# A change to a kernel

A Trainium2 kernel in Tile for eight cores. Each change is traced through the code before it is run; then its result is given, and at the end why.

## The inputs

From the reference program:

~~~python
kernel_name = 'mk_rec_standalone_d1_rec_eca47e'
def setup_float32(seed: int = 0):
    np.random.seed(seed)
    _w = jnp.asarray
    def _rec_inputs():
        import jax
        import jax.numpy as jnp
        _rk = jax.random.key(0)
        r_x = -0.000520686 + 1.00062 * jax.random.normal(jax.random.fold_in(_rk, 1), (4096, 32, 16), jnp.float32)
        return r_x
    r_x = _rec_inputs()
    def _L0_rec_setup():
        import jax, jax.numpy as jnp
        import numpy as np
        EPS = 1e-05
        ROWS, FIELDS, EMB = (4096, 32, 16)
        def _batchnorm(h, gamma, beta):
            mean = jnp.mean(h, axis=(0, 2), keepdims=True)
            var = jnp.var(h, axis=(0, 2), keepdims=True)
            return (h - mean) * jax.lax.rsqrt(var + EPS) * gamma[None, :, None] + beta[None, :, None]
        def _cin_layer(out, x, W, b, gamma, beta):
            r, _, e = x.shape
            h = jnp.einsum('rne,rfe->rnfe', out, x).reshape(r, -1, e)
            h = jnp.einsum('rce,oc->roe', h, W) + b[None, :, None]
            return _batchnorm(h, gamma, beta)
        key = jax.random.key(0)
        k = jax.random.split(key, 5)
        x = jax.random.normal(k[0], (ROWS, FIELDS, EMB), dtype=jnp.float32)
        W1 = jax.random.normal(k[1], (128, 1024), dtype=jnp.float32) * (1.0 / np.sqrt(1024))
        b1 = jax.random.normal(k[2], (128,), dtype=jnp.float32) * 0.01
        W2 = jax.random.normal(k[3], (128, 2048), dtype=jnp.float32) * (1.0 / np.sqrt(2048))
        b2 = jax.random.normal(k[4], (128,), dtype=jnp.float32) * 0.01
        g1 = jnp.ones((128,), jnp.float32)
        beta1 = jnp.zeros((128,), jnp.float32)
        g2 = jnp.ones((128,), jnp.float32)
        beta2 = jnp.zeros((128,), jnp.float32)
        return {'x': x, 'W1': W1, 'b1': b1, 'g1': g1, 'beta1': beta1, 'W2': W2, 'b2': b2, 'g2': g2, 'beta2': beta2}
    _L0_rec_all = _L0_rec_setup()
    _L0_rec_in = {k: v for k, v in _L0_rec_all.items() if k in ('W1', 'b1', 'g1', 'beta1', 'W2', 'b2', 'g2', 'beta2', )}
    del _L0_rec_all
    return {
        "r_x": r_x,
        "L0_rec_W1": _L0_rec_in["W1"],
        "L0_rec_b1": _L0_rec_in["b1"],
        "L0_rec_g1": _L0_rec_in["g1"],
        "L0_rec_beta1": _L0_rec_in["beta1"],
        "L0_rec_W2": _L0_rec_in["W2"],
        "L0_rec_b2": _L0_rec_in["b2"],
        "L0_rec_g2": _L0_rec_in["g2"],
        "L0_rec_beta2": _L0_rec_in["beta2"],
    }
def setup_inputs():
    return {k: jnp.asarray(v).astype(jnp.bfloat16) for k, v in setup_float32(0).items()}
~~~

## The kernel

This version passes the check below.

~~~python
from concourse import mybir
import concourse.bass as bass
MARKS = (0, 1, 2, 3, 8, 12, 16)
GROUPS = [(0, 1, 3), (0, 4, 3), (1, 4, 3), (2, 4, 3), (4, 5, 1), (3, 4, 3)]
POOL_GROUP = 5
ALL = [list(range(8))]
EPS = 1e-5
NTOK = 65536.0
def input_shard_spec():
    return {"r_x": (("core_a", "core_b", "hbm"), None, None)}
def kernel(tc, ins, outs):
    nc = tc.nc
    bf, f32 = mybir.dt.bfloat16, mybir.dt.float32
    A = mybir.ActivationFunctionType
    O = mybir.AluOpType
    X = mybir.AxisListType.X
    E = mybir.EngineType
    x, out = ins["r_x"], outs[0]
    diffs = set([0])
    for i, j, n in GROUPS:
        for k in range(n):
            d = (MARKS[j + k] - MARKS[i]) % 32
            diffs.add(min(d, 32 - d))
    assert diffs == set(range(17))
    with (
        tc.sbuf_pool(name="cst", bufs=1) as cp,
        tc.sbuf_pool(name="wrk", bufs=1) as wp,
        tc.tile_pool(name="dr", bufs=1, space=bass.MemoryType.DRAM) as dp,
        tc.psum_pool(name="ps", bufs=1) as pp,
        tc.manual_schedule(engines={E.PE, E.DVE, E.Activation, E.Pool, E.SP}),
    ):
        early = tc.sbuf_pool(name="early", bufs=1)
        ep = early.__enter__()
        cnt = [0]
        def psum(shape, dtype, bank):
            cnt[0] += 1
            return pp.tile(shape, dtype, name=f"ps{cnt[0]}", offset=2048 * bank)
        def p1_tile():
            return ep.tile([128, 3, 512], bf, name="p1", tag="p1", bufs=7)
        def psq_tile():
            return ep.tile([128, 1, 512], bf, name="psq", tag="psq", bufs=2)
        spare = {"p1": [p1_tile()], "psq": [psq_tile()]}
        wz = ep.tile([128, 512], bf, name="wz")
        nc.vector.memset(wz[:], 0.0)
        def keep_warm(n, bank):
            pz = psum([128, 512], f32, bank)
            for _ in range(n):
                nc.tensor.matmul(pz[:], lhsT=wz[:, 0:128], rhs=wz[:], start=True, stop=True)
        xs = ep.tile([128, 4, 32, 16], bf, name="xs")
        xv = x.rearrange("(p a) f e -> p a (f e)", a=4)
        w1 = ep.tile([128, 1024], bf, name="w1")
        w2 = ep.tile([128, 2048], bf, name="w2")
        nc.sync.dma_start(out=xs[:, 0].rearrange("p f e -> p (f e)"), in_=xv[:, 0])
        nc.scalar.dma_start(out=xs[:, 1].rearrange("p f e -> p (f e)"), in_=xv[:, 1])
        nc.scalar.dma_start(out=w1[:], in_=ins["L0_rec_W1"][:, :])
        nc.scalar.dma_start(out=w2[:], in_=ins["L0_rec_W2"][:, :])
        nc.sync.dma_start(out=xs[:, 2:4].rearrange("p a f e -> p a (f e)"), in_=xv[:, 2:4])
        warm = cp.tile([128, 1], f32, name="warm")
        nc.vector.memset(warm[:], 1.0)
        nc.scalar.activation(out=warm[:], in_=warm[:], func=A.Sqrt)
        ident = cp.tile([128, 128], bf, name="ident")
        nc.gpsimd.memset(ident[:], 1.0)
        nc.gpsimd.affine_select(out=ident[:], in_=ident[:], compare_op=O.is_equal, fill=0.0, base=0,
                                pattern=[[-1, 128]], channel_multiplier=1)
        perm = ep.tile([128, 6, 4, 32], bf, name="perm")
        idq = ident[:].rearrange("p (q f) -> p q f", q=4)
        for n_, m in enumerate(MARKS[1:]):
            nc.vector.tensor_copy(out=perm[:, n_, :, 0 : 32 - m], in_=idq[:, :, m:32])
            nc.vector.tensor_copy(out=perm[:, n_, :, 32 - m : 32], in_=idq[:, :, 0:m])
        gb_raw = cp.tile([128, 4], bf, name="gb_raw")
        e16 = cp.tile([64, 128], f32, name="e16")
        nc.gpsimd.memset(e16[:], 0.0)
        for i in range(4):
            nc.gpsimd.affine_select(out=e16[:], in_=e16[:], compare_op=O.not_equal, fill=1.0, base=-16 * i,
                                    pattern=[[-1, 16], [0, 8]], channel_multiplier=1)
        mask4 = cp.tile([64, 4], f32, name="mask4")
        nc.gpsimd.memset(mask4[:], 1.0)
        nc.gpsimd.affine_select(out=mask4[:], in_=mask4[:], compare_op=O.is_ge, fill=0.0, base=0,
                                pattern=[[-16, 4]], channel_multiplier=1)
        nc.gpsimd.affine_select(out=mask4[:], in_=mask4[:], compare_op=O.is_ge, fill=0.0, base=15,
                                pattern=[[16, 4]], channel_multiplier=-1)
        m1 = cp.tile([8, 128], bf, name="m1")
        nc.gpsimd.memset(m1[:], 1.0)
        nc.gpsimd.affine_select(out=m1[:], in_=m1[:], compare_op=O.is_equal, fill=0.0, base=0,
                                pattern=[[0, 16], [1, 8]], channel_multiplier=-1)
        m2 = cp.tile([8, 4, 8, 4], bf, name="m2")
        nc.gpsimd.memset(m2[:], 0.0)
        for j in range(4):
            nc.gpsimd.memset(m2[:, j, :, j], -1.0 / NTOK)
        nc.gpsimd.affine_select(out=m2[:], in_=m2[:], compare_op=O.is_equal, fill=0.0, base=0,
                                pattern=[[0, 4], [1, 8], [0, 4]], channel_multiplier=-1)
        we = ep.tile([128, 48, 48], bf, name="we")
        w1v = w1[:].rearrange("o (u v) -> o u v", u=32)
        def wdiag(u0, v0):
            return bass.AP(we.tensor, 48 * u0 + v0, [list(we.ap[0]), [49, 32]])
        wslot, pairs = {}, [None] * 17
        n0 = 1
        for g, (i, j, n) in enumerate(GROUPS):
            for k in range(n):
                half = (MARKS[j + k] - MARKS[i]) % 32 == 16
                wslot[g, k] = 16 if half else n0
                pairs[wslot[g, k]] = (MARKS[i], MARKS[j + k])
                n0 += not half
        pairs[0] = (0, 0)
        wsum = ep.tile([128, 16, 32], bf, name="wsum")
        def weight_sums(g, eng):
            i, j, n = GROUPS[g]
            n -= (g, n - 1) in wslot and wslot[g, n - 1] == 16
            u, v, dv = MARKS[i], MARKS[j], MARKS[j + 1] - MARKS[j] if n > 1 else 1
            a, b = wdiag(u, v), wdiag(v, u)
            a = bass.AP(a.tensor, a.offset, [a.ap[0], [dv, n], [49, 32]])
            b = bass.AP(b.tensor, b.offset, [b.ap[0], [48 * dv, n], [49, 32]])
            eng.tensor_tensor(out=wsum[:, wslot[g, 0] : wslot[g, 0] + n], in0=a, in1=b, op=O.add)
        rt = [ep.tile([128, 6, 512], bf, name=f"rt{a}") for a in range(4)]
        xt = cp.tile([128, 4, 512], bf, name="xt")
        w1t = ep.tile([128, 17, 128], bf, name="w1t")
        def xpose(dst, a):
            for k in range(4):
                for q in range(4):
                    nc.tensor.transpose(dst[32 * q : 32 * q + 32, 128 * k : 128 * k + 128], xs[:, a, :, 4 * k + q], ident[:])
        def rotmm(a, n, bank):
            t = psum([128, 512], f32, bank)
            nc.tensor.matmul(t[:], lhsT=perm[:, n].rearrange("p q f -> p (q f)"), rhs=xt[:, a], start=True, stop=True)
            return rt[a][:, n], t[:]
        xd1 = [None] + [dp.tile([4, 64, 512], bf, name=f"xd1_{a}") for a in range(1, 4)]
        xd2 = [dp.tile([32, 4, 512], bf, name=f"xd2_{a}") for a in range(4)]
        def spread(a):
            for h in range(2):
                nc.sync.dma_start(out=xd1[a][:, 32 * h : 32 * h + 32], in_=xt[:, a])
        def rotate(a):
            nc.sync.dma_start(out=rt[a][:, 0:3], in_=bass.AP(xd1[a].tensor, 512, [[64 * 512, 4], [512, 32], [1, 1536]]))
            for m in (4, 5, 6):
                nc.sync.dma_start(out=rt[a][:, m - 1], in_=xd1[a][:, MARKS[m] : MARKS[m] + 32])
        def write2(a):
            if a < 3:
                nc.sync.dma_start(out=xd2[a][:].rearrange("f q t -> q f t"), in_=xt[:, a])
                return
            for g in range(2):
                nc.sync.dma_start(out=xd2[a][:].rearrange("f q t -> f (q t)").rearrange("f (g q t) -> g q f t", g=2, q=4)[g],
                                  in_=xt[:, a, 256 * g : 256 * g + 256])
        psq0 = ep.tile([128, 1, 512], bf, name="psq0")
        keep_warm(5, 5)
        px = [psum([128, 1024], bf, b) for b in (7, 6)]
        xpose(px[0][:, 0:512], 0)
        nc.vector.tensor_copy(out=xt[:, 0], in_=px[0][:, 0:512])
        nc.vector.tensor_copy(out=we[:, 0:32, 0:32], in_=w1v)
        xpose(px[1][:, 0:512], 1)
        nc.vector.tensor_copy(out=xt[:, 1], in_=px[1][:, 0:512])
        rots = [rotmm(0, n, n) for n in range(4)]
        for n in range(3):
            nc.scalar.copy(out=rots[n][0], in_=rots[n][1])
        nc.vector.tensor_copy(out=we[:, 0:32, 32:48], in_=we[:, 0:32, 0:16])
        nc.vector.tensor_copy(out=we[:, 32:48], in_=we[:, 0:16])
        for g in range(6):
            weight_sums(g, nc.vector if g < 2 else nc.gpsimd)
        xpose(px[1][:, 512:1024], 2)
        nc.vector.tensor_copy(out=xt[:, 2], in_=px[1][:, 512:1024])
        spread(1)
        spread(2)
        rotate(1)
        rotate(2)
        rots.append(rotmm(0, 4, 0))
        rots.append(rotmm(0, 5, 1))
        nc.scalar.copy(out=rots[3][0], in_=rots[3][1])
        nc.vector.tensor_copy(out=rots[5][0], in_=rots[5][1])
        nc.scalar.copy(out=rots[4][0], in_=rots[4][1])
        def rest_of_x():
            xpose(px[0][:, 512:1024], 3)
            nc.scalar.copy(out=xt[:, 3], in_=px[0][:, 512:1024])
            spread(3)
            write2(0)
            for k, nm in enumerate(("g1", "beta1", "g2", "beta2")):
                nc.sync.dma_start(out=gb_raw[:, k : k + 1], in_=ins["L0_rec_" + nm][:].unsqueeze(1))
            rotate(3)
        def xsrc(a, j):
            s = xd2[a][:].rearrange("(f j) q t -> j f q t", j=4)[j]
            return s.rearrange("f q t -> f (q t)").unsqueeze(0).to_broadcast([16, 8, 2048])
        def weights(b):
            pw = psum([128, 4, 128], bf, (4, 5, 6, 4)[b])
            for d in range(4 * b, 4 * b + 4):
                for q in range(4):
                    nc.tensor.transpose(pw[32 * q : 32 * q + 32, d % 4], wsum[:, d] if d else wdiag(0, 0), ident[:])
            nc.scalar.copy(out=w1t[:, 4 * b : 4 * b + 4], in_=pw[:])
        weights(0)
        nc.scalar.activation(out=psq0[:, 0], in_=xt[:, 0], func=A.Square)
        weights(1)
        pw = psum([128, 128], bf, 2)
        for q in range(4):
            nc.tensor.transpose(pw[32 * q : 32 * q + 32], wdiag(*pairs[16]), ident[:])
        nc.scalar.copy(out=w1t[:, 16], in_=pw[:])
        stp = [[cp.tile([128, (11, 16)[l]], f32, name=f"stp{l}{k}") for k in range(2)] for l in range(2)]
        sdt = [cp.tile([128, 6], f32, name=f"sdt{k}") for k in range(2)]
        for l in range(2):
            nc.gpsimd.memset(stp[l][0][:], 0.0)
            nc.gpsimd.memset(stp[l][1][:], 0.0)
            nc.gpsimd.memset(stp[l][1][:, (10, 15)[l] : (11, 16)[l]], EPS / 8.0)
            nc.gpsimd.memset(sdt[l][:], 0.0)
        nc.gpsimd.memset(sdt[1][64:128, 4:5], EPS / 8.0)
        dup = cp.tile([128, 64], bf, name="dup")
        gb = cp.tile([128, 4], f32, name="gb")
        bn = cp.tile([128, 2], f32, name="bn")
        b16 = cp.tile([128, 2], f32, name="b16")
        bm = cp.tile([64, 4], f32, name="bm")
        def pool_consts():
            nc.gpsimd.tensor_tensor(out=dup[:], in0=ident[:, 0:64], in1=ident[:, 64:128], op=O.add)
            nc.gpsimd.tensor_copy(out=gb[:], in_=gb_raw[:])
            for l in range(2):
                nc.gpsimd.tensor_scalar(out=bn[:, l : l + 1], in0=gb[:, 2 * l + 1 : 2 * l + 2], scalar1=NTOK, scalar2=None, op0=O.mult)
            for l in range(2):
                nc.gpsimd.tensor_scalar(out=b16[:, l : l + 1], in0=gb[:, 2 * l + 1 : 2 * l + 2], scalar1=16.0, scalar2=None, op0=O.mult)
            nc.gpsimd.tensor_scalar(out=bm[:], in0=mask4[:], scalar1=bn[0:64, 0:1], scalar2=None, op0=O.mult)
        zs = {}
        def newz(l, a):
            zs[l, a] = wp.tile([128, 2048], bf, name="z", tag="z", bufs=6)
            return zs[l, a]
        def esum(z, dst, lo, n=2048):
            t = wp.tile([128, 1024], bf, name="tree", tag="tree", bufs=1)
            nc.vector.tensor_tensor(out=t[lo:, 0 : n // 2], in0=z[lo:, 0 : n // 2], in1=z[lo:, n // 2 : n], op=O.add)
            while n > 512:
                n //= 2
                nc.vector.tensor_tensor(out=t[lo:, 0 : n // 2], in0=t[lo:, 0 : n // 2], in1=t[lo:, n // 2 : n], op=O.add)
            nc.vector.tensor_tensor(out=dst, in0=t[lo:, 0:128], in1=t[lo:, 128:256], op=O.add)
        def src(a, m, n):
            return rt[a][:, m - 1 : m - 1 + n] if m else xt[:, a : a + 1]
        def sq(a):
            p = spare["psq"].pop() if spare["psq"] else psq_tile()
            nc.scalar.activation(out=p[:, 0], in_=src(a, 0, 1)[:, 0], func=A.Square)
            return p
        def prod(a, g):
            i, j, n = GROUPS[g]
            eng = nc.gpsimd if g == POOL_GROUP or g == 4 and a in (1, 2) else nc.vector
            p = spare["p1"].pop() if spare["p1"] else p1_tile()
            in0 = src(a, i, 1)
            eng.tensor_tensor(out=p[:, 0:n], in0=in0.to_broadcast([128, n, 512]) if n > 1 else in0,
                              in1=src(a, j, n), op=O.mult)
            return p
        def l1mm(acc, p, d, k, first, last, half=None):
            for q in range(4):
                s = slice(32 * q, 32 * q + 32)
                if half is None:
                    nc.tensor.matmul(acc[q], lhsT=w1t[s, d, :], rhs=p[s, k, :], start=first, stop=last)
                    continue
                for g in range(2):
                    nc.tensor.matmul(acc[q][64 * g : 64 * g + 64, 256 * half : 256 * half + 256],
                                     lhsT=w1t[s, d, 64 * half : 64 * half + 64], rhs=p[s, k, 256 * g : 256 * g + 256],
                                     start=first, stop=last)
        def bank_sum(t, z, dst):
            nc.vector.tensor_scalar(out=z, in0=t, scalar1=1.0, scalar2=0.0, op0=O.mult, op1=O.add, accum_out=dst)
        def bank_id(t, z, dst):
            nc.scalar.activation(out=z, in_=t, func=A.Identity, accum_out=dst)
        def bank_sq(t, dst):
            n = t.shape[1]
            junk = cp.tile([128, 512], bf, name="junk", tag="junk", bufs=2)
            nc.scalar.activation(out=junk[:, 0:n], in_=t, func=A.Square, scale=1.0 / 256.0, accum_out=dst)
        hx, xx = {}, {}
        def load_x(a, j):
            xx[a, j] = wp.tile([128, 2048], bf, name="xx", tag="xx", bufs=8)
            nc.sync.dma_start(out=xx[a, j][:], in_=xsrc(a, j))
        def load_h(a, i):
            hx[a, i] = wp.tile([128, 2048], bf, name="hx", tag="hx", bufs=8)
            if a < 3:
                nc.sync.dma_start(out=hx[a, i][:],
                                  in_=zs[0, a][16 * i : 16 * i + 16, :].unsqueeze(1).to_broadcast([16, 8, 2048]))
                return
            for g in range(2):
                nc.sync.dma_start(out=hx[a, i][:, 1024 * g : 1024 * g + 1024],
                                  in_=zs[0, a][64 * g + 16 * i : 64 * g + 16 * i + 16, 0:1024].unsqueeze(1).to_broadcast([16, 8, 1024]))
        def load_xh(a, part=slice(0, 8)):
            for f, n in (((load_x, 0), (load_h, 0), (load_x, 1), (load_x, 2), (load_x, 3),
                          (load_h, 1), (load_h, 2), (load_h, 3))[part]):
                f(a, n)
        sqs = {0: psq0}
        for a in range(4):
            bank = 4 * (a % 2)
            if a < 2:
                acc = psum([128, 2048], f32, bank)
                accq = [acc[:, 512 * q : 512 * q + 512] for q in range(4)]
            else:
                accq = [psum([128, 512], f32, bank + q)[:] for q in range(4)]
            ps = {0: prod(a, 0)}
            ps[POOL_GROUP] = prod(a, POOL_GROUP)
            for g in range(1, 5):
                ps[g] = prod(a, g)
            half = 0 if a == 3 else None
            l1mm(accq, sqs[a], 0, 0, True, False, half)
            for g in range(6):
                for k in range(GROUPS[g][2]):
                    l1mm(accq, ps[g], wslot[g, k], k, False, g == 5 and k == 2, half)
                if (a, g) == (0, 0):
                    weights(2)
                    weights(3)
                if (a, g) == (0, 1):
                    rest_of_x()
            if a == 3:
                pool_consts()
            for b in {0: (1, 2), 1: (3,)}.get(a, ()):
                sqs[b] = sq(b)
            if a < 3:
                z = newz(0, a)
            if a < 2:
                bank_id(acc[:], z[:], stp[0][0][:, a : a + 1])
                nc.scalar.activation(out=acc[:], in_=acc[:], func=A.Square, scale=1.0 / 256.0,
                                     accum_out=stp[0][1][:, a : a + 1])
            elif a == 2:
                acc2 = accq
        acc3, ps3 = accq, ps
        load_xh(0, slice(0, 6))
        early.__exit__(None, None, None)
        late = tc.tile_pool(name="late", bufs=1, reuse_waits="tile")
        lp = late.__enter__()
        rcv1 = lp.tile([128, 8, 256], bf, name="rcv1")
        rA = lp.tile([128, 8, 384], bf, name="rA")
        rB = lp.tile([128, 8, 128], bf, name="rB")
        ot = lp.tile([128, 8, 4, 192], bf, name="ot")
        P2 = {}
        def prod2(a, c):
            P2[a, c] = lp.tile([128, 2048], bf, name="p2", tag="p2", bufs=16)
            eng = nc.gpsimd if c in ((2, 6, 10, 14), (3, 7, 11, 15), (3, 7, 11, 15), (3, 7))[a] else nc.vector
            eng.tensor_tensor(out=P2[a, c][:], in0=hx[a, c // 4][:], in1=xx[a, c % 4][:], op=O.mult)
        w2v = w2[:].rearrange("o (i p j) -> o i j p", i=4, j=4)
        z2, z3 = zs[0, 2], newz(0, 3)
        s2c = lambda k, q: stp[0][k][:, 2 + q : 3 + q]
        for q in (0, 1):
            bank_id(acc2[q], z2[:, 512 * q : 512 * q + 512], s2c(0, q))
            bank_sq(acc2[q], s2c(1, q))
        for q in (2, 3):
            bank_sum(acc2[q], z2[:, 512 * q : 512 * q + 512], s2c(0, q))
        for q in (2, 3):
            bank_sq(acc2[q], s2c(1, q))
        pw2 = psum([128, 4, 4, 128], bf, 0)
        for i in range(4):
            for j in range(4):
                nc.tensor.transpose(pw2[:, i, j], w2v[:, i, j], ident[:])
        raw = cp.tile([128, 4, 64], f32, name="raw")
        pr = psum([128, 3, 64], f32, 2)
        def row_sums(b):
            for e in range(16):
                nc.tensor.matmul(pr[:, b], lhsT=zs[0, b][:, 128 * e : 128 * e + 128], rhs=ident[:, 64:128], start=e == 0, stop=e == 15)
        row_sums(0)
        row_sums(1)
        for q in range(4):
            bank_sum(acc3[q][:, 0:256], z3[:, 256 * q : 256 * q + 256], stp[0][0][:, 6 + q : 7 + q])
            r = (q + 2) % 4
            bank_sq(acc3[r][:, 0:256], stp[0][1][:, 6 + r : 7 + r])
        l1mm(acc3, sqs[3], 0, 0, True, False, 1)
        for g in range(6):
            for k in range(GROUPS[g][2]):
                l1mm(acc3, ps3[g], wslot[g, k], k, False, g == 5 and k == 2, 1)
        w2t = cp.tile([128, 4, 4, 128], bf, name="w2t")
        nc.scalar.copy(out=w2t[:].rearrange("p i j o -> p (i j o)"), in_=pw2[:].rearrange("p i j o -> p (i j o)"))
        psel = psum([128, 512], f32, 0)
        for j in range(4):
            nc.tensor.matmul(psel[:, 128 * j : 128 * j + 128], lhsT=m1[:], start=True, stop=True,
                             rhs=m2[:, j].rearrange("b f j -> b (f j)").unsqueeze(1).to_broadcast([8, 4, 32]))
        sel = cp.tile([128, 4, 128], bf, name="sel")
        def gather(dst, *parts):
            with tc.collective(replica_groups=ALL, shared_outs=[dst[:]], sems=1) as cc:
                (recv,) = cc.sems
                n = 0
                for o, i in parts:
                    n += cc.remote_dma_broadcast_einops(o, i, remote_sem=recv, repeat="R p f -> S p R f")
                cc.wait_inc(recv, n, acquire=[dst[:]])
        def stats_out(l):
            st = cp.tile([128, 2], f32, name=f"st{l}")
            sta = cp.tile([128, 2, 8, 2], f32, name=f"sta{l}")
            if l == 0:
                for k in range(2):
                    nc.vector.tensor_reduce(out=st[0:64, k : k + 1], in_=stp[l][k][0:64], op=O.add, axis=X)
                for k in range(2):
                    nc.vector.tensor_reduce(out=st[64:128, k : k + 1], in_=stp[l][k][64:128, 6:10], op=O.add, axis=X)
                gather(sta, (sta[0:64, 0], st[0:64]), (sta[0:64, 1], st[64:128]))
            else:
                for k in range(2):
                    nc.vector.tensor_reduce(out=st[:, k : k + 1], in_=stp[l][k][:], op=O.add, axis=X)
                return sta, st
            return sta
        def stats_in(nm, sta, p, h):
            tot = cp.tile([128, 2], f32, name=f"tot{nm}")
            nc.vector.tensor_reduce(out=tot[p], in_=sta[p, 0:h].rearrange("p h r k -> p k (h r)"), op=O.add, axis=X)
            v = cp.tile([128, 3], f32, name=f"v{nm}")
            nc.vector.scalar_tensor_tensor(out=v[p, 0:1], in0=tot[p, 0:1], scalar=1.0 / NTOK / NTOK, in1=tot[p, 0:1],
                                           op0=O.mult, op1=O.mult)
            nc.vector.tensor_scalar(out=v[p, 0:1], in0=tot[p, 1:2], scalar1=v[p, 0:1], scalar2=EPS,
                                    op0=O.subtract, op1=O.max)
            nc.scalar.activation(out=v[p, 0:1], in_=v[p, 0:1], func=A.Sqrt)
            if nm != "h":
                nc.vector.tensor_scalar(out=v[p, 2:3], in0=tot[p, 0:1], scalar1=-16.0 / NTOK, scalar2=None, op0=O.mult)
            nc.vector.reciprocal(out=v[p, 1:2], in_=v[p, 0:1])
            return tot if nm == "h" else v[p, 2:3], v[p, 1:2]
        def affine(nm, mean, rstd, gam, bet16, p=slice(0, 128)):
            ab = cp.tile([128, 2], f32, name=f"ab{nm}")
            nc.vector.tensor_scalar(out=ab[p, 0:1], in0=rstd, scalar1=gam, scalar2=None, op0=O.mult)
            nc.vector.scalar_tensor_tensor(out=ab[p, 1:2], in0=mean, scalar=ab[p, 0:1], in1=bet16,
                                           op0=O.mult, op1=O.add)
            return ab
        sta = stats_out(0)
        prod2(0, 0)
        prod2(0, 2)
        tot, rstd = stats_in("h", sta, slice(0, 64), 2)
        nc.scalar.copy(out=sel[:].rearrange("p j f -> p (j f)"), in_=psel[:])
        gate = dp.tile([64, 32], f32, name="gate")
        nc.sync.dma_start(out=gate[:], in_=sta[0:64].rearrange("p h r k -> p (h r k)"))
        load_xh(0, slice(6, 8))
        for a in range(1, 4):
            write2(a)
        load_xh(1)
        sn4 = cp.tile([64, 2, 4], f32, name="sn4")
        nc.vector.tensor_scalar(out=sn4[:, 0], in0=mask4[:], scalar1=rstd, scalar2=gb[0:64, 0:1], op0=O.mult, op1=O.mult)
        pe_ = psum([128, 8], f32, 3)
        nc.tensor.matmul(pe_[:, 0:4], lhsT=e16[:], rhs=sn4[:, 0], start=True, stop=True)
        nc.vector.scalar_tensor_tensor(out=sn4[:, 1], in0=sn4[:, 0], scalar=tot[0:64, 0:1], in1=bm[:], op0=O.mult, op1=O.subtract)
        pe2 = psum([128, 8], f32, 1)
        nc.tensor.matmul(pe2[:, 0:4], lhsT=e16[:], rhs=sn4[:, 1], start=True, stop=True)
        sc = cp.tile([128, 2, 4], f32, name="sc")
        w2s = cp.tile([128, 4, 4, 128], bf, name="w2s")
        w2n = cp.tile([128, 4, 4, 128], bf, name="w2n")
        nc.vector.tensor_scalar(out=w2s[:, 0], in0=w2t[:, 0], scalar1=pe_[:, 0:1], scalar2=None, op0=O.mult)
        nc.scalar.copy(out=sc[:, 0], in_=pe_[:, 0:4])
        nc.scalar.copy(out=sc[:, 1], in_=pe2[:, 0:4])
        for i in range(1, 4):
            nc.scalar.activation(out=w2s[:, i], in_=w2t[:, i], func=A.Copy, scale=sc[:, 0, i : i + 1])
        row_sums(2)
        nc.scalar.copy(out=raw[:, 0:3], in_=pr[:])
        for i in range(4):
            nc.scalar.activation(out=w2n[:, i], in_=w2t[:, i], func=A.Copy, scale=sc[:, 1, i : i + 1])
        load_xh(2)
        load_xh(3)
        for q in range(4):
            bank_id(acc3[q][:, 256:512], z3[:, 1024 + 256 * q : 1280 + 256 * q], sdt[0][:, q : q + 1])
            bank_sq(acc3[q][:, 256:512], sdt[1][:, q : q + 1])
        for c in (1, *range(3, 16)):
            prod2(0, c)
        vt = cp.tile([128, 128], bf, name="vt")
        vt3 = cp.tile([128, 128], bf, name="vt3")
        nc.gpsimd.memset(vt3[:], 0.0)
        ones = cp.tile([128, 128], f32, name="ones")
        nc.gpsimd.memset(ones[:], 1.0)
        dg = cp.tile([128, 2, 64], f32, name="dg")
        nc.gpsimd.memset(dg[:], 0.0)
        d2a = cp.tile([128, 384], bf, name="d2a")
        d2b = cp.tile([128, 128], bf, name="d2b")
        def linear(accq, a, start, stop):
            for q in range(4):
                s = slice(32 * q, 32 * q + 32)
                nc.tensor.matmul(accq[q], lhsT=vt[s, :], rhs=xt[s, a, :], start=start, stop=stop)
        def chunk(accq, a, c, q, start, stop):
            nc.tensor.matmul(accq[q], lhsT=w2s[:, c // 4, c % 4, :],
                             rhs=P2[a, c][:, 512 * q : 512 * q + 512], start=start, stop=stop)
        def evac2(acc, a):
            z = newz(1, a)
            nc.scalar.activation(out=z[:], in_=acc[:], func=A.Identity, accum_out=stp[1][0][:, 3 + a : 4 + a])
            nc.scalar.activation(out=acc[:], in_=acc[:], func=A.Square, scale=1.0 / 256.0,
                                 accum_out=stp[1][1][:, 3 + a : 4 + a])
        acc = [psum([128, 512], f32, q) for q in range(4)]
        accq = [t[:] for t in acc]
        for qs in ((0, 1), (3, 2)):
            for c in range(2):
                for q in qs:
                    chunk(accq, 0, c, q, c == 0, False)
        for c in range(2, 16):
            for q in range(4):
                chunk(accq, 0, c, q, False, False)
            if c == 9:
                pv = psum([128, 128], f32, 4)
                for k in range(16):
                    nc.tensor.matmul(pv[:], lhsT=sel[:, k % 4, :], rhs=w2n[:, k // 4, k % 4, :], start=k == 0, stop=k == 15)
                nc.scalar.copy(out=vt[:], in_=pv[:])
                nc.scalar.copy(out=vt3[96:128], in_=pv[96:128])
                pr = psum([128, 64], f32, 5)
                for e in range(8):
                    nc.tensor.matmul(pr[:], lhsT=z3[:, 1024 + 128 * e : 1152 + 128 * e], rhs=dup[:], start=e == 0, stop=e == 7)
                nc.scalar.copy(out=raw[:, 3], in_=pr[:])
        linear(accq, 0, False, True)
        z = newz(1, 0)
        for q in range(4):
            bank_id(accq[q], z[:, 512 * q : 512 * q + 512], stp[1][0][:, q : q + 1])
            bank_sq(accq[q], stp[1][1][:, q : q + 1])
        std = cp.tile([128, 2], f32, name="std")
        for k in range(2):
            nc.vector.tensor_reduce(out=sdt[k][64:128, 5:6], in_=stp[0][k][64:128, 0:6], op=O.add, axis=X)
        for k in range(2):
            nc.vector.tensor_reduce(out=std[:, k : k + 1], in_=sdt[k][:], op=O.add, axis=X)
        staD = cp.tile([128, 2, 8, 2], f32, name="staD")
        for c in range(16):
            prod2(1, c)
            if c == 7:
                gather(staD, (staD[64:128, 0], std[64:128]), (staD[64:128, 1], std[0:64]))
        ov = out.rearrange("(r p a) c -> p r (a c)", r=8, p=128)
        for a in range(1, 4):
            if a < 3:
                acc = psum([128, 2048], f32, 4 * (a % 2))
                accq = [acc[:, 512 * q : 512 * q + 512] for q in range(4)]
            else:
                units = [(256 * u, 256) for u in range(7)] + [(1792, 128), (1920, 128)]
                acc3 = [psum([128, n], f32, (4 + b) % 8) for b, (lo, n) in enumerate(units)]
                accq = [t[:] for t in acc3]
            if a < 3:
                linear(accq, a, True, False)
            else:
                def unit_linear(us):
                    for u in us:
                        lo, n = units[u]
                        q, o = lo // 256 % 4, lo // 1024 * 256 + lo % 256
                        nc.tensor.matmul(accq[u], lhsT=vt[32 * q : 32 * q + 32, :], rhs=xt[32 * q : 32 * q + 32, 3, o : o + n],
                                         start=True, stop=False)
                def unit_chunk(u, c):
                    lo, n = units[u]
                    nc.tensor.matmul(accq[u], lhsT=w2s[:, c // 4, c % 4, :], rhs=P2[3, c][:, lo : lo + n],
                                     start=False, stop=c == 15)
                unit_linear(range(4))
            if a < 3:
                for c in range(16):
                    for q in range(4):
                        chunk(accq, a, c, q, False, c == 15)
                    if (a, c) == (2, 9):
                        pb = psum([128, 2, 64], f32, 4)
                        nc.tensor.matmul(pb[:].rearrange("p k c -> p (k c)"), lhsT=ones[:], rhs=dg[:].rearrange("p k c -> p (k c)"),
                                         start=True, stop=True)
                        nc.scalar.copy(out=dg[:], in_=pb[:])
                for c in range(6):
                    prod2(a + 1, c)
                if a == 1:
                    totd, rstdd = stats_in("d", staD, slice(64, 128), 2)
                    abd = affine("d", totd, rstdd, gb[64:128, 0:1], b16[64:128, 0:1], slice(64, 128))
                    for k in range(2):
                        nc.vector.tensor_scalar(out=dg[64:128, k], in0=ident[64:128, 64:128], scalar1=abd[64:128, k : k + 1],
                                                scalar2=None, op0=O.mult)
                evac2(acc, a)
                for c in range(6, 16):
                    if c == 6:
                        esum(zs[1, a - 1], d2a[:, 128 * (a - 1) : 128 * a], 0)
                    prod2(a + 1, c)
            else:
                esum(zs[1, 2], d2a[:, 256:384], 0)
                gather(rA, (rA[:], d2a[:]))
                snd1 = cp.tile([128, 256], bf, name="snd1")
                s4 = snd1[:].rearrange("p (a c) -> p a c", a=4)
                nc.vector.tensor_tensor(out=raw[:], in0=raw[:], in1=dg[:, 0:1].to_broadcast([128, 4, 64]), op=O.mult)
                nc.vector.tensor_tensor(out=s4, in0=raw[:], in1=dg[:, 1:2].to_broadcast([128, 4, 64]), op=O.add)
                gather(rcv1, (rcv1[:], snd1[:]))
                nc.gpsimd.tensor_copy(out=ot[:, :, :, 0:64], in_=rcv1[:].rearrange("p r (a c) -> p r a c", a=4))
                z = newz(1, 3)
                t = wp.tile([128, 1024], bf, name="tree", tag="tree", bufs=1)
                for u, (lo, n) in enumerate(units):
                    if u == 0:
                        for c in range(16):
                            for v in range(4):
                                unit_chunk(v, c)
                    if u == 4:
                        unit_linear(range(4, 8))
                    if u == 8:
                        nc.tensor.matmul(accq[8], lhsT=vt3[:], rhs=xt[:, 3, 384:512], start=True, stop=False)
                    if u > 3:
                        for c in range(16):
                            unit_chunk(u, c)
                    bank_sum(acc3[u][:], z[:, lo : lo + n], stp[1][0][:, 6 + u : 7 + u])
                    bank_sq(acc3[u][:], stp[1][1][:, 6 + u : 7 + u])
                    if u == 8:
                        sta, st = stats_out(1)
                    w = n
                    d = z[:, lo : lo + n]
                    while w > 128:
                        w //= 2
                        e = t[:, 512 - w : 512]
                        nc.vector.tensor_tensor(out=e, in0=d[:, 0:w], in1=d[:, w : 2 * w], op=O.add)
                        d = e
                    if u == 0:
                        nc.vector.tensor_copy(out=t[:, 0:128], in_=d)
                    else:
                        nc.vector.tensor_tensor(out=d2b[:] if u == 8 else t[:, 0:128], in0=t[:, 0:128], in1=d, op=O.add)
        with tc.collective(replica_groups=ALL, shared_outs=[sta[:], rB[:]], sems=2) as cc:
            n0 = cc.remote_dma_broadcast_einops(sta[:, 0], st[:], remote_sem=cc.sems[0], repeat="R p f -> S p R f")
            n1 = cc.remote_dma_broadcast_einops(rB[:], d2b[:], remote_sem=cc.sems[1], repeat="R p f -> S p R f")
            cc.wait_inc(cc.sems[0], n0, acquire=[sta[:]])
            cc.wait_inc(cc.sems[1], n1, acquire=[rB[:]])
        tot, rstd = stats_in("2", sta, slice(0, 128), 1)
        s2 = affine("2", tot, rstd, gb[:, 2:3], b16[:, 1:2])
        def scale(t):
            nc.vector.tensor_scalar(out=t, in0=t, scalar1=s2[:, 0:1], scalar2=s2[:, 1:2], op0=O.mult, op1=O.add)
        bank = [0]
        def turn(r, lo, hi, copy):
            pt = psum([128, 4, 128], bf, (5 + bank[0] % 4) % 8)
            bank[0] += 1
            for a in range(lo, hi):
                nc.tensor.transpose(pt[:, a], rA[:, r, 128 * a : 128 * a + 128] if a < 3 else rB[:, r], ident[:])
            copy(out=ot[:, r, lo:hi, 64:192], in_=pt[:, lo:hi])
            nc.sync.dma_start(out=ov[:, r, 192 * lo : 192 * hi], in_=ot[:, r, lo:hi].rearrange("p a c -> p (a c)"))
        scale(rA[:, 0, 0:256])
        nc.scalar.activation(out=rA[:, 0, 256:384], in_=rA[:, 0, 256:384], func=A.Identity, scale=s2[:, 0:1], bias=s2[:, 1:2])
        turn(0, 0, 2, nc.scalar.copy)
        scale(rB[:, 0:2])
        turn(0, 2, 4, nc.scalar.copy)
        scale(rA[:, 1])
        scale(rA[:, 2:4])
        scale(rB[:, 2:4])
        turn(1, 0, 4, nc.vector.tensor_copy)
        for r in range(2, 8):
            turn(r, 0, 4, nc.scalar.copy)
            if r in (2, 4):
                scale(rA[:, r + 2 : r + 4])
                scale(rB[:, r + 2 : r + 4])
        late.__exit__(None, None, None)
~~~

## The check

Each version is built for the chip and then run in the instruction-level simulator with its race detector on. The run must end, and the outputs must be finite and agree with the reference within bounds. A version can fail by a data race, a semaphore race, a deadlock, NaN or inf, wrong values, a read of memory that it has not written, or a refusal by the build. The simulator fills memory that was never written with NaN and refuses most reads of bytes that still belong to an earlier tile. Tile gives a tile its slot at its first write; tiles of one tag take their slots in the order in which the code first writes them, while other ready work may be reordered; a deadlock over slots is found when the kernel is built.

## Change 1, to the kernel above

~~~diff
--- before.py
+++ after.py
@@ -176,24 +176,24 @@
             s = xd2[a][:].rearrange("(f j) q t -> j f q t", j=4)[j]
             return s.rearrange("f q t -> f (q t)").unsqueeze(0).to_broadcast([16, 8, 2048])
         def weights(b):
-            pw = psum([128, 4, 128], bf, (4, 5, 6, 4)[b])
+            pw = psum([128, 4, 128], bf, (4, 5, 4, 5)[b])
             for d in range(4 * b, 4 * b + 4):
                 for q in range(4):
                     nc.tensor.transpose(pw[32 * q : 32 * q + 32, d % 4], wsum[:, d] if d else wdiag(0, 0), ident[:])
             nc.scalar.copy(out=w1t[:, 4 * b : 4 * b + 4], in_=pw[:])
+        def weights16():
+            pw = psum([128, 128], bf, 6)
+            for q in range(4):
+                nc.tensor.transpose(pw[32 * q : 32 * q + 32], wdiag(*pairs[16]), ident[:])
+            nc.scalar.copy(out=w1t[:, 16], in_=pw[:])
         weights(0)
         nc.scalar.activation(out=psq0[:, 0], in_=xt[:, 0], func=A.Square)
-        weights(1)
-        pw = psum([128, 128], bf, 2)
-        for q in range(4):
-            nc.tensor.transpose(pw[32 * q : 32 * q + 32], wdiag(*pairs[16]), ident[:])
-        nc.scalar.copy(out=w1t[:, 16], in_=pw[:])
-        stp = [[cp.tile([128, (11, 16)[l]], f32, name=f"stp{l}{k}") for k in range(2)] for l in range(2)]
+        stp = [[cp.tile([128, (13, 16)[l]], f32, name=f"stp{l}{k}") for k in range(2)] for l in range(2)]
         sdt = [cp.tile([128, 6], f32, name=f"sdt{k}") for k in range(2)]
         for l in range(2):
             nc.gpsimd.memset(stp[l][0][:], 0.0)
             nc.gpsimd.memset(stp[l][1][:], 0.0)
-            nc.gpsimd.memset(stp[l][1][:, (10, 15)[l] : (11, 16)[l]], EPS / 8.0)
+            nc.gpsimd.memset(stp[l][1][:, (12, 15)[l] : (13, 16)[l]], EPS / 8.0)
             nc.gpsimd.memset(sdt[l][:], 0.0)
         nc.gpsimd.memset(sdt[1][64:128, 4:5], EPS / 8.0)
         dup = cp.tile([128, 64], bf, name="dup")
@@ -250,7 +250,7 @@
             nc.scalar.activation(out=z, in_=t, func=A.Identity, accum_out=dst)
         def bank_sq(t, dst):
             n = t.shape[1]
-            junk = cp.tile([128, 512], bf, name="junk", tag="junk", bufs=2)
+            junk = cp.tile([128, 1024], bf, name="junk", tag="junk", bufs=1)
             nc.scalar.activation(out=junk[:, 0:n], in_=t, func=A.Square, scale=1.0 / 256.0, accum_out=dst)
         hx, xx = {}, {}
         def load_x(a, j):
@@ -273,16 +273,23 @@
         for a in range(4):
             bank = 4 * (a % 2)
             if a < 2:
-                acc = psum([128, 2048], f32, bank)
-                accq = [acc[:, 512 * q : 512 * q + 512] for q in range(4)]
+                acc = [psum([128, 1024], f32, bank + 2 * h) for h in range(2)]
+                accq = [acc[q // 2][:, 512 * (q % 2) : 512 * (q % 2) + 512] for q in range(4)]
             else:
                 accq = [psum([128, 512], f32, bank + q)[:] for q in range(4)]
             ps = {0: prod(a, 0)}
             ps[POOL_GROUP] = prod(a, POOL_GROUP)
             for g in range(1, 5):
                 ps[g] = prod(a, g)
+            if a in (1, 2):
+                t, zp, b = pending
+                bank_sum(t[:], zp[:, 1024:2048], stp[0][0][:, 2 + b : 3 + b])
+                bank_sq(t[:], stp[0][1][:, 2 + b : 3 + b])
             half = 0 if a == 3 else None
             l1mm(accq, sqs[a], 0, 0, True, False, half)
+            if a == 0:
+                weights(1)
+                weights16()
             for g in range(6):
                 for k in range(GROUPS[g][2]):
                     l1mm(accq, ps[g], wslot[g, k], k, False, g == 5 and k == 2, half)
@@ -298,9 +305,9 @@
             if a < 3:
                 z = newz(0, a)
             if a < 2:
-                bank_id(acc[:], z[:], stp[0][0][:, a : a + 1])
-                nc.scalar.activation(out=acc[:], in_=acc[:], func=A.Square, scale=1.0 / 256.0,
-                                     accum_out=stp[0][1][:, a : a + 1])
+                bank_id(acc[0][:], z[:, 0:1024], stp[0][0][:, a : a + 1])
+                bank_sq(acc[0][:], stp[0][1][:, a : a + 1])
+                pending = (acc[1], z, a)
             elif a == 2:
                 acc2 = accq
         acc3, ps3 = accq, ps
@@ -319,13 +326,12 @@
             eng.tensor_tensor(out=P2[a, c][:], in0=hx[a, c // 4][:], in1=xx[a, c % 4][:], op=O.mult)
         w2v = w2[:].rearrange("o (i p j) -> o i j p", i=4, j=4)
         z2, z3 = zs[0, 2], newz(0, 3)
-        s2c = lambda k, q: stp[0][k][:, 2 + q : 3 + q]
-        for q in (0, 1):
-            bank_id(acc2[q], z2[:, 512 * q : 512 * q + 512], s2c(0, q))
-            bank_sq(acc2[q], s2c(1, q))
-        for q in (2, 3):
+        s2c = lambda k, q: stp[0][k][:, 4 + q : 5 + q]
+        bank_id(acc2[0], z2[:, 0:512], s2c(0, 0))
+        bank_sq(acc2[0], s2c(1, 0))
+        for q in (2, 3, 1):
             bank_sum(acc2[q], z2[:, 512 * q : 512 * q + 512], s2c(0, q))
-        for q in (2, 3):
+        for q in (2, 3, 1):
             bank_sq(acc2[q], s2c(1, q))
         pw2 = psum([128, 4, 4, 128], bf, 0)
         for i in range(4):
@@ -339,9 +345,9 @@
         row_sums(0)
         row_sums(1)
         for q in range(4):
-            bank_sum(acc3[q][:, 0:256], z3[:, 256 * q : 256 * q + 256], stp[0][0][:, 6 + q : 7 + q])
+            bank_sum(acc3[q][:, 0:256], z3[:, 256 * q : 256 * q + 256], stp[0][0][:, 8 + q : 9 + q])
             r = (q + 2) % 4
-            bank_sq(acc3[r][:, 0:256], stp[0][1][:, 6 + r : 7 + r])
+            bank_sq(acc3[r][:, 0:256], stp[0][1][:, 8 + r : 9 + r])
         l1mm(acc3, sqs[3], 0, 0, True, False, 1)
         for g in range(6):
             for k in range(GROUPS[g][2]):
@@ -367,7 +373,7 @@
                 for k in range(2):
                     nc.vector.tensor_reduce(out=st[0:64, k : k + 1], in_=stp[l][k][0:64], op=O.add, axis=X)
                 for k in range(2):
-                    nc.vector.tensor_reduce(out=st[64:128, k : k + 1], in_=stp[l][k][64:128, 6:10], op=O.add, axis=X)
+                    nc.vector.tensor_reduce(out=st[64:128, k : k + 1], in_=stp[l][k][64:128, 8:12], op=O.add, axis=X)
                 gather(sta, (sta[0:64, 0], st[0:64]), (sta[0:64, 1], st[64:128]))
             else:
                 for k in range(2):
@@ -393,8 +399,10 @@
             nc.vector.scalar_tensor_tensor(out=ab[p, 1:2], in0=mean, scalar=ab[p, 0:1], in1=bet16,
                                            op0=O.mult, op1=O.add)
             return ab
+        P2[0, 0] = lp.tile([128, 2048], bf, name="p2", tag="p2", bufs=16)
+        nc.gpsimd.tensor_tensor(out=P2[0, 0][:, 0:1024], in0=hx[0, 0][:, 0:1024], in1=xx[0, 0][:, 0:1024], op=O.mult)
         sta = stats_out(0)
-        prod2(0, 0)
+        nc.vector.tensor_tensor(out=P2[0, 0][:, 1024:2048], in0=hx[0, 0][:, 1024:2048], in1=xx[0, 0][:, 1024:2048], op=O.mult)
         prod2(0, 2)
         tot, rstd = stats_in("h", sta, slice(0, 64), 2)
         nc.scalar.copy(out=sel[:].rearrange("p j f -> p (j f)"), in_=psel[:])
@@ -477,7 +485,7 @@
             bank_sq(accq[q], stp[1][1][:, q : q + 1])
         std = cp.tile([128, 2], f32, name="std")
         for k in range(2):
-            nc.vector.tensor_reduce(out=sdt[k][64:128, 5:6], in_=stp[0][k][64:128, 0:6], op=O.add, axis=X)
+            nc.vector.tensor_reduce(out=sdt[k][64:128, 5:6], in_=stp[0][k][64:128, 0:8], op=O.add, axis=X)
         for k in range(2):
             nc.vector.tensor_reduce(out=std[:, k : k + 1], in_=sdt[k][:], op=O.add, axis=X)
         staD = cp.tile([128, 2, 8, 2], f32, name="staD")
~~~

### Trace

1. The hunks in order:
- `weights(b)`: banks become (4,5,4,5). The slot-16 block becomes `weights16()` in bank 6 (was bank 2). `weights(1)` is no longer called up front. `stp[0]` widens from 11 to 13 columns and its EPS column moves from 10 to 12.
- `junk`: one 1024-wide buffer instead of two of 512.
- Layer 1 loop: for a < 2, `acc` is two [128,1024] tiles. The second half is drained one trip later through `pending`. `weights(1)` and `weights16()` follow the first `l1mm` of a = 0.
- Evacuation: `bank_id` and `bank_sq` on `acc[0]`; `acc[1]` is left pending.
- `acc2`: columns 4..7, with bank 1 moved from ACT to DVE for the sum.
- `acc3` first half: columns 8..11. `stats_out` reads 8:12, and the later reduce reads 0:8.
- `P2[0, 0]`: columns 0:1024 on Pool before `stats_out(0)`, the rest on DVE after it.

2. Are the weights in place when read? Running `GROUPS` by hand gives g0 slots 1,2,3; g1 slots 4,5,16; g2 slots 6,7,8; g3 slots 9,10,11; g4 slot 12; g5 slots 13,14,15. The first `l1mm` reads slot 0, and g0 reads 1..3, all from `weights(0)`. `weights(1)` gives 4..7 and `weights16()` gives 16, both emitted before g1. `weights(2)` and `weights(3)` follow g0, so 8..15 exist before g2. Every read has an earlier writer.

3. Do the weight banks collide? `keep_warm` used bank 5, long before. `px[1]` sits in bank 6, and its last read is the DVE copy into `xt[:, 2]`, emitted earlier; `weights16` waits for that. `weights(2)` waits for the ACT copy of `weights(0)` in bank 4, and `weights(3)` for that of `weights(1)` in bank 5. On ACT the copies run in emission order, and none needs a later PE instruction. `px[0]` in bank 7 is untouched until `rest_of_x()`. The a = 0 accumulators hold banks 0..3, so the transposes interleaved with the open groups clear no written-bits there. The old slot-16 use of bank 2 has no leftover reader.

4. Are the accumulator halves right? `accq[q] = acc[q // 2][:, 512 * (q % 2) ...]` puts q = 0,1 in the first two banks and q = 2,3 in the next two. Each row tile keeps its own bank, so no two of them write one bank at the same time, which the Trainium skill (PSUM page) rules out for TensorE writes from different row tiles.

5. Does the delayed drain cycle? Trip a = 0 sets `pending = (acc[1], z, 0)` on banks 2,3. In trip a = 1, DVE emits its products and then `bank_sum(t[:], zp[:, 1024:2048], ...)`, while ACT emits `bank_sq`; both wait on PE work of a = 0 and neither on PE work of a = 1. The a = 1 matmuls fill banks 4..7. Trip a = 2 drains banks 6,7 of a = 1 before emitting its matmuls into banks 0..3, whose readers were emitted in trips 0 and 1. Trip a = 3 fills banks 4..7, drained at the ends of trip 1 and in trip 2. Nothing is left pending, because a = 2 does not set it.

6. Could `p1` (7 slots, 6 per trip) block DVE ahead of a drain the PE needs? The a = 1 products wait for the a = 0 matmuls to release slots, and those depend on no a = 1 drain. The a = 2 products wait for the a = 1 matmuls, which use banks 4..7 and not pending banks 2,3. The a = 3 products wait for a = 2 matmuls, which need banks 2,3; their `bank_sum` is earlier on DVE. For `psq`, `sq(3)` waits for the release of `sqs[1]` by a = 1 matmuls, and ACT's pending `bank_sq` precedes it. No cycle exists.

7. Can ACT and DVE read one bank together? `bank_sum` and `bank_sq` both read `t`. They name the same tile, and same-bank accesses by two engines within a tensor are serialized by Tile. The halves on ACT are in other banks. A read spanning two banks is allowed by the Trainium skill (advanced details page: multiple PSUM banks with a single instruction).

8. `junk` is 1 × 2048 bytes where there were 2 × 1024, so space is unchanged. Only ACT writes it and nobody reads it. `t.shape[1]` is at most 1024. `stp` goes from 44 to 52 bytes per partition, which is negligible.

9. Columns: a = 0,1 first halves go to 0,1; pending halves to 2,3; `acc2` to 4..7; `acc3` to 8..11; EPS to 12 of `stp[0][1]`. Rows 0:64 sum all 13, EPS included once. Rows 64:128 sum 8:12 for the fourth slice, and `sdt` column 5 takes 0:8, three slices complete; the `sdt` EPS stays at column 4. Each total is counted once with scale 1/256 throughout.

10. `acc2` reordering: `pw2` covers banks 0,1 (4 KiB) and waits for `acc2[0]` on ACT and `acc2[1]` on both engines. `pr` waits for bank 2. These drains need only a = 2 matmuls. `row_sums(0)` and `load_h(0, 0)` read all of `zs[0, 0]`, whose second half was emitted in trip 1, so both have writers.

11. `P2[0, 0]` on Pool: does it block the gather behind it? It reads `hx[0, 0]` and `xx[0, 0]`, loaded by `load_xh(0, slice(0, 6))`, which needs only `zs[0, 0]` and `xd2[0]`. It also waits for early tiles under its slot, whose accessors are all emitted before it. None depends on the gather or another core. The operands are bf16 SBUF, legal on Pool.

12. Two engines now write that slot. Could DVE write columns 1024:2048 before the earlier owner is finished? DVE does not follow Pool through the bytes, as the halves are disjoint, and PE may still be reading `w1t` and `ps3`. The late pool has `reuse_waits="tile"`, and how it treats a second writer is not printed. Tile generates all semaphores and its releases cover tile accesses, so nothing printed shows a missing wait. Each `chunk` call reads within one half (q = 0,1 the first, q = 2,3 the second) and waits for the writer of that half. A residue of doubt remains.

13. The weighing: banks, columns, slots and weights all close, and no cycle was found. The riskiest new access is the DVE half of `P2[0, 0]`, closed by Tile's tracking of the tile's slot. Any failure would most likely be a reuse race there. The forecast is a pass.

Verdict before the run: it passes the check (chance of passing: 86 in 100).

### Result

The version passed the check.

## Why change 1 passed

A near version deadlocked:

~~~text
concourse.bass_interp.DeadlockException: Deadlock detected!
Tile ps14_358 (needed by I-359, InstMatmult from kernel.py::187) is waiting for a slot of tag 'offset=4096 bytes=2048 bufs=1 align_bytes=32' of pool 'ps' (bufs=1); live tiles on the bytes of that tag's free slots: ps12_324.
Tile p1_503 (needed by I-504, InstTensorTensor from kernel.py::234) is waiting for a slot of tag 'p1' (without tag= or offset=, a tile's tag is its name) of pool 'early' (bufs=7); all of that tag's slots are held by p1_110, p1_326, p1_328, p1_330, p1_332, p1_334, p1_501.
If the tiles on a line above must be live at the same time, raise bufs= for their tag or give some of them another tag.
[cut]
~~~

From that version to this one:

~~~diff
--- before.py
+++ after.py
@@ -177,5 +177,5 @@
             return s.rearrange("f q t -> f (q t)").unsqueeze(0).to_broadcast([16, 8, 2048])
         def weights(b):
-            pw = psum([128, 4, 128], bf, (4, 5, 6, 4)[b])
+            pw = psum([128, 4, 128], bf, (4, 5, 4, 5)[b])
             for d in range(4 * b, 4 * b + 4):
                 for q in range(4):
@@ -183,5 +183,5 @@
             nc.scalar.copy(out=w1t[:, 4 * b : 4 * b + 4], in_=pw[:])
         def weights16():
-            pw = psum([128, 128], bf, 2)
+            pw = psum([128, 128], bf, 6)
             for q in range(4):
                 nc.tensor.transpose(pw[32 * q : 32 * q + 32], wdiag(*pairs[16]), ident[:])
~~~

The risky move is to issue `weights16()` after the first `l1mm` of trip 0. By then that `l1mm` has written all four accumulator banks, 0 to 3.

In the near version `weights16` used bank 2. Counting `psum` calls makes ps12 the second accumulator half, placed at bank 2, and ps14 the `weights16` tile. The message agrees: ps14_358 waits at `offset=4096`, which is 2048 * 2, while ps12_324 is live there.

ps12 stays live until its remaining `l1mm` calls and the delayed drain finish. Those `l1mm` matmuls stand behind the `weights16` transposes in TensorE's program order, and slot 16 is read by the last product of g1. So the cycle closes while building.

The `p1` line follows from this. Six products of trip 0 and one of trip 1 hold all 7 slots, and the stalled matmuls would release the first six.

Here `pw = psum([128, 128], bf, 6)` keeps it out of banks 0 to 3. Bank 6 last held `px[1]`, read by an earlier DVE copy. `(4, 5, 4, 5)[b]` keeps `weights(2)` off bank 6. Its old bank 6 would only have waited for an ACT copy (not run).

In the kernel before the change bank 2 was safe because the slot-16 block came before any accumulator write. The code and the message together give the rule: where `manual_schedule` fixes an engine's order, as here, a tile first written on that engine cannot take a bank whose live owner needs later work on the same engine.

On a chip. No chip run of this version is shown, and a pass in the simulator leaves that open.

The trace in hindsight. The forecast was right. Step 3 decided it: it put trip 0's accumulators in banks 0..3 and `weights16` in bank 6, whose earlier reader is a DVE copy. Steps 5 and 6 closed the delayed drain and the `p1` slots. One detail of step 10 is false, without effect on the forecast: `row_sums(0)` reads all of `zs[0, 0]`, but `load_h(0, 0)` reads only its partitions 0 to 15, over all columns; the second half of those columns does have its writer in trip 1. Step 12 rested on how the late pool treats a second writer, which is not printed, and left a doubt about the DVE half of `P2[0, 0]`; the passing run showed no race there in the simulator. Step 13 named that access as the riskiest, whereas the near version broke at the bank of `weights16`.

To carry over. When PSUM work is moved to after an accumulation group's first write, compare its bank with every bank that group still holds. Where `manual_schedule` fixes TensorE's order, a tile placed on a live accumulator bank, ahead of that accumulator's remaining matmuls on TensorE, deadlocks the build.
